# A change to a kernel

A Trainium2 kernel in Tile. Each change is traced through the code before it is run; then its result is given, and at the end why.

## The inputs

From the reference program:

~~~python
kernel_name = 'mk_adj_resnorm_d4_adj_64_d46c98'
~~~

The reference program's inputs, by name, type and shape:

~~~text
x: float32 [3327, 64]
adj: float32 [3327, 3327]
L0_gnn_W: float32 [64, 128]
L1_gnn_weight: float32 [64, 64]
L1_gnn_bias: float32 [64]
L2_gnn_W: float32 [128, 64]
L2_gnn_b: float32 [64]
L3_gnn_weight: float32 [64, 64]
L3_gnn_bias: float32 [64]
~~~

## The kernel

This version passes the check below. Parts that the changes do not touch are left out, as marked.

~~~python
from contextlib import ExitStack
import concourse.bass as bass
import concourse.tile as tile
from concourse import mybir
from concourse._compat import with_exitstack
from concourse.masks import make_identity
FP = mybir.dt.float32
BF = mybir.dt.bfloat16
FR = mybir.dt.float32r
I32 = mybir.dt.int32
U16 = mybir.dt.uint16
U8 = mybir.dt.uint8
AF = mybir.ActivationFunctionType
ALU = mybir.AluOpType
AX = mybir.AxisListType
PSUM = bass.MemoryType.PSUM
N = 3327
P = 128
NB = 26
NP = NB * P
D = 64
CH = 832
HC = CH // 2
NCH = NP // CH
ORDER = (0, 3, 1, 2)
GROUPS = {0: (0, 6), 3: (20, 26), 1: (6, 13), 2: (13, 20)}
ORDER2 = (2, 3, 1, 0)
GROUPS2 = {2: (13, 19), 3: (19, 26), 1: (7, 13), 0: (0, 7)}
GB = 7
PAIRS = [0, 1, 2, 3, 4, 5, 10, 11, 12, 6, 7, 8, 9]
EARLY = 9
LN_EPS = 1e-5
MIN_NORM = 1e-15
MAP_MIN = 1e-15
TANH_CLIP = 1.0 - 1e-5
N0 = 0.25
C1, C2, C3 = 0.666678, 0.39892487, 0.31451103
LN_SHIFT = 40
RSQRT_MAGIC = 1597463007.0
S_FAR = 60.0
F3 = -0.40563387
FD = -1.39663527
FB = 0.04357218
FG = 1.76325574
NEAR_SS = S_FAR * LN_EPS / (1.0 - S_FAR / D) if S_FAR < D else 1e30
MAX_NEIGH = 100
LN2 = 0.6931471805599453
LATE_RANKS = 3
LATE_LAG = 2
L0_SPILL = 6
L0_LAG = 3
L1_ENGINES = "GVGGGV"
L1_AHEAD = 6
L1_LAST = 4
L1_GROUP = 2
OWN1_AT = 3
EPILOGUE1_AT = 7
OWN2_AT = 10
LATE_AT = 3
ORDER3 = (2, 1, 0, 3)
EARLY3 = (7, 8, 9, 10, 11, 12, 4, 5, 6)
LATE3 = (0, 1, 2, 3)
AHEAD3 = (4, 5)
L3_AMONG = {2: (3, 5, 7, 9, 11, 12), 3: (1, 2, 3, 4, 5, 6, 7, 8, 9, 10, 11)}
L3_ENGINES = "SGSGSSGSGSSGSGSGSG" + "SGSGSG" + "SSSSSSSSSSSS" + "SG" * 8
L3_FIRST = 2
M16 = 9
BITS_AHEAD = 2
BITS_AHEAD_WIDE = 6
@with_exitstack
def four_gnn_layers_kernel(
    ctx: ExitStack,
    tc: tile.TileContext,
    x: bass.AP,
    xt: bass.AP,
    adjt: bass.AP,
    w0t: bass.AP,
    w1: bass.AP,
    b1: bass.AP,
    w2: bass.AP,
    b2: bass.AP,
    w3: bass.AP,
    b3: bass.AP,
    out: bass.AP,
):
    nc = tc.nc
    const = ctx.enter_context(tc.tile_pool(name="const", bufs=1))
    nodes = ctx.enter_context(tc.tile_pool(name="nodes", bufs=1))
    small = ctx.enter_context(tc.tile_pool(name="small", bufs=2))
    adjp = ctx.enter_context(tc.tile_pool(name="adjp", bufs=4))
    yp = ctx.enter_context(tc.tile_pool(name="yp", bufs=2))
    w0 = const.tile([D, 2, D], FP, name="w0")
    nc.scalar.dma_start(out=w0, in_=w0t.rearrange("(t k) f -> k t f", t=2))
    ident = const.tile([P, P], FP, name="ident")
    make_identity(nc, ident)
    basis = const.tile([D, D], FP, name="basis")
    nc.gpsimd.memset(basis, -1.0 / 56)
    nc.gpsimd.affine_select(
        out=basis, in_=basis, compare_op=ALU.not_equal, fill=55.0 / 56, base=0,
        pattern=[[-1, D]], channel_multiplier=1,
    )
    nc.gpsimd.memset(basis[0:1, :], 0.125)
    nc.gpsimd.memset(basis[:, 0:1], 0.125)
    def issue_after(ins, other):
        tc.add_manual_dep(
            ins.ins, other.ins.name,
            mybir.DependencyInfo(mybir.DependencyClass.NoSync, mybir.DependencyReason.DATA),
            reason="order",
        )
    def turn(t, dst, behind=None):
        m = const.tile([P, 2], FP, name="turn_m", bufs=2)[0 : t.shape[0], :]
        issued = nc.vector.tensor_reduce(m[:, 0:1], t, axis=AX.X, op=ALU.add)
        if behind is not None:
            issue_after(issued, behind)
        nc.vector.scalar_tensor_tensor(
            m[:, 1:2], m[:, 0:1], -0.125, t[:, 0:1], op0=ALU.mult, op1=ALU.add
        )
        nc.vector.tensor_scalar(m[:, 1:2], m[:, 1:2], 1.0 / 7, None, op0=ALU.mult)
        nc.vector.tensor_scalar(dst[:, 1:D], t[:, 1:D], m[:, 1:2], None, op0=ALU.add)
        return nc.vector.tensor_scalar(dst[:, 0:1], m[:, 0:1], 0.125, None, op0=ALU.mult)
    nc.vector.tensor_add(w0[:, 0, :], w0[:, 0, :], ident[0:D, 0:D])
    w0r = const.tile([D, 2, D], FP, name="w0r")
    for k in range(2):
        turned = turn(w0[:, k, :], w0r[:, k, :])
    w1s = const.tile([D, D], FP, name="w1s")
    w2s = const.tile([D, 2, D], FP, name="w2s")
    w3s = const.tile([P, D], FP, name="w3s")
    b2s = const.tile([1, D], FP, name="b2s")
    bias = {name: const.tile([P, 1, D], FP, name=f"bias_{name}") for name in ("b1", "b3")}
    def load_weights():
        nc.sync.dma_start(out=w1s, in_=w1)
        nc.sync.dma_start(out=w2s, in_=w2.rearrange("(t k) f -> k t f", t=2))
        for h in range(2):
            nc.sync.dma_start(out=w3s[h * D : (h + 1) * D, :], in_=w3)
        nc.sync.dma_start(out=b2s, in_=b2.partition_broadcast(1))
        nc.sync.dma_start(out=bias["b1"][:, 0, :], in_=b1.partition_broadcast(P))
        nc.sync.dma_start(out=bias["b3"][:, 0, :], in_=b3.partition_broadcast(P))
    sign = const.tile([P, 1], FP, name="sign")
    nc.gpsimd.memset(sign, 1.0)
    nc.gpsimd.memset(sign[0:1, :], -1.0)
    nc.gpsimd.memset(sign[D : D + 1, :], -1.0)
    exp_bias = const.tile([P, 1], FP, name="exp_bias")
    nc.gpsimd.memset(exp_bias, 0.5 * LN_SHIFT * 0.6931471805599453)
    ln_eps = const.tile([P, 1], FP, name="ln_eps")
    nc.gpsimd.memset(ln_eps, LN_EPS)
    far_bias = const.tile([P, 1], FP, name="far_bias")
    nc.gpsimd.memset(far_bias, FB - 0.5)
    tri = const.tile([P, P], BF, name="tri")
    nc.gpsimd.memset(tri, -1.0)
    nc.gpsimd.affine_select(
        out=tri, in_=tri, compare_op=ALU.is_gt, fill=0.0, base=0,
        pattern=[[-1, P]], channel_multiplier=1,
    )
    nc.gpsimd.affine_select(
        out=tri, in_=tri, compare_op=ALU.not_equal, fill=float(MAX_NEIGH), base=0,
        pattern=[[-1, P]], channel_multiplier=1,
    )
    nc.gpsimd.memset(tri[:, P - 1 : P], -1.0)
    minus = const.tile([P, P], BF, name="minus")
    nc.gpsimd.memset(minus, -1.0)
    minus_last = const.tile([P, 1], FP, name="minus_last")
    last_bias = const.tile([P, 1], FP, name="last_bias")
    for t, value in ((minus_last, -1.0), (last_bias, 200.0)):
        nc.gpsimd.memset(t, 0.0)
        nc.gpsimd.affine_select(
            out=t, in_=t, compare_op=ALU.not_equal, fill=value, base=1 - P,
            pattern=[[0, 1]], channel_multiplier=1,
        )
    nothing = const.tile([P, 1], FP, name="nothing")
    deg = const.tile([P, NB], FP, name="deg")
    ones = const.tile([P, 1], FP, name="ones")
    nc.gpsimd.memset(ones, 1.0)
    real = const.tile([P, NB], FP, name="real")
    nc.gpsimd.memset(real, 1.0)
    nc.gpsimd.affine_select(
        out=real, in_=real, compare_op=ALU.is_ge, fill=0.0, base=N - 1,
        pattern=[[-P, NB]], channel_multiplier=-1,
    )
    near = const.tile([P, NB], FP, name="near_nodes")
    n_near = const.tile([1, 1], I32, name="n_near")
    om = const.tile([P, NB], FP, name="om")
    scale1 = const.tile([P, NB], FP, name="scale1")
    scale2 = const.tile([P, NB], FP, name="scale2")
    w1r = const.tile([D, D], FP, name="w1r")
    wl1 = const.tile([P, D + 2], FP, name="wl1")
    wl2 = const.tile([P, 2 * D], FP, name="wl2")
    nc.gpsimd.memset(wl1, 0.0)
    nc.gpsimd.memset(wl2, 0.0)
    rank = nodes.tile([P, NCH - 1, NB, CH], U8, name="rank")
    xr = nodes.tile([P, NB, D], FP, name="xr")
    nc.gpsimd.memset(xr[:, :, 0:1], 0.0)
    sums = nodes.tile([P, NP], FP, name="sums")
    xu = nodes.tile([P, NB, D + 2], FP, name="xu")
    uw = nodes.tile([P, 2, NP], FP, name="uw")
    ut, wt = uw[:, 0, :], uw[:, 1, :]
    twice = nodes.tile([P, GB, 2, D], FP, name="twice")
    last_a = nodes.tile([P, CH], FP, name="last_a")
    last_more = nodes.tile([P, CH], U8, name="last_more")
    y_last = nodes.tile([P, GB, D], FP, name="y_last")
    ss_last = nodes.tile([P, GB], FP, name="ss_last")
    x3 = xu[:, :, 0:D]
    last_rank = uw.rearrange("p t n -> p (t n)").bitcast(U8)[:, 0 : NB * CH]
    last_rank = last_rank.rearrange("p (b i) -> p b i", b=NB)
    def load_adj(c, jp, t=None):
        if isinstance(t, list):
            for k in range(2):
                nc.sync.dma_start(out=t[k], in_=adjt[c, 2 * jp + k])
            return t
        if t is None:
            t = adjp.tile([P, 2, CH], FP, name="adj", tag="adj")
        nc.sync.dma_start(out=t, in_=adjt[c, 2 * jp : 2 * jp + 2].rearrange("b p i -> p b i"))
        return t
    class Banks:
        def __init__(self, stack, name):
            self.pool = stack.enter_context(tc.tile_pool(name=name, bufs=1, space=PSUM))
            self.turns = [0, 1, 2]
        def pair(self, which=None):
            if which is None:
                which = self.turns.pop(0)
                self.turns.append(which)
            return self.pool.tile([P, 2, 512], FP, name=f"two{which}", tag=f"two{which}")
        def short(self):
            which = self.turns.pop(0)
            self.turns.insert(1, which)
            return self.pair(which)
        def one(self, which):
            return self.pool.tile([P, 512], FP, name=f"one{which}", tag=f"one{which}")
    def per_block(t, nb, width):
        if len(t.shape) == 3:
            t = t.rearrange("p t c -> p (t c)")
        return t[:, 0 : nb * width].rearrange("p (b f) -> p b f", f=width)
    def col(t, nb, width=D):
        return t[:, 0:nb].unsqueeze(2).to_broadcast([P, nb, width])
    def blocks_of(c, groups=GROUPS):
        return (*groups[c], groups[c][1] - groups[c][0])
    class Work:
        def __init__(self, nb, bank=None):
            self.nb, self.bank, self.tiles = nb, bank, {}
        def __call__(self, name):
            in_psum = ("root", "ss", "s", "a")
            if self.bank is None or name not in in_psum:
                if name not in self.tiles:
                    self.tiles[name] = small.tile([P, GB], FP, name=name, tag=name)
                return self.tiles[name][:, 0 : self.nb]
            k = GB * (D + in_psum.index(name))
            return self.bank[:, k : k + self.nb]
# ... lines 247 to 274 left out
    def all_of(steps):
        while True:
            try:
                next(steps)
            except StopIteration as end:
                return end.value
    def step(steps, behind):
        issued = next(steps, None)
        if issued is None:
            return False
        if behind is not None:
            for ins in issued if isinstance(issued, list) else [issued]:
                issue_after(ins, behind)
        return True
    def sum_of_squares(y, nb, s, alone=False, sq=None, made=None):
        width = y.shape[2]
        if sq is None:
            sq = small.tile([P, GB, D], FP, name="sq", tag="sq", bufs=1)
        if alone:
            nc.vector.tensor_mul(sq[:, 0:nb, 0:width], y, y)
        else:
            squares = nc.scalar.activation(sq[:, 0:nb, 0:width], y, AF.Square)
            if made is not None:
                made.append(squares)
        return nc.vector.tensor_reduce(s, sq[:, 0:nb, 0:width], axis=AX.X, op=ALU.add)
    def variance(s, work):
        v = work("var")
        return v, nc.vector.tensor_scalar(v, s, 1.0 / D, LN_EPS, op0=ALU.mult, op1=ALU.add)
    def deviation(s, work):
        return rsqrt(variance(s, work)[0], work)
    def table_root(s, work, behind=None):
        y, h = work("root"), work("part")
        issued = nc.scalar.activation(y, s, AF.Abs_reciprocal_sqrt, bias=ln_eps, scale=1.0 / D)
        if behind is not None:
            issue_after(issued, behind)
        nc.vector.scalar_tensor_tensor(h, s, D * LN_EPS, y, op0=ALU.add, op1=ALU.mult)
        nc.vector.tensor_mul(h, h, y)
        nc.vector.scalar_tensor_tensor(y, h, -3.0 * D, y, op0=ALU.add, op1=ALU.mult)
        return y
    def table_norm(s, work):
        y, h = work("root"), work("part")
        nc.scalar.activation(y, s, AF.Abs_reciprocal_sqrt)
        nc.vector.tensor_mul(h, s, y)
        nc.vector.tensor_mul(h, h, y)
        nc.vector.scalar_tensor_tensor(h, h, -10.0 / 3, h, op0=ALU.add, op1=ALU.mult)
        nc.vector.scalar_tensor_tensor(y, h, 5.0, y, op0=ALU.add, op1=ALU.mult)
        return y
    def node_tile(name):
        return yp.tile([P, GB, D], FP, name=name, tag="y")
    def keep_sums(c, acc, row, both=False):
        for h in range(2):
            issued = (nc.vector.tensor_copy if both and h == 0 else nc.scalar.copy)(
                sums[row : row + D, bass.ds(c * CH + h * HC, HC)], acc[h * D : (h + 1) * D, 0:HC]
            )
            if h == 0:
                first = issued
        return first
    def halves(t):
        return t.rearrange("p (h c) -> p h c", h=2)
    def aggregate_pair(acc, x, a2, jp, first, last, behind=None):
        for k in (1, 0):
            a = a2[k] if isinstance(a2, list) else a2[:, k, :]
            for h in range(2):
                issued = nc.tensor.matmul(
                    acc[h * D : (h + 1) * D, 0:HC], lhsT=x[:, 2 * jp + k, 0:D],
                    rhs=a[:, bass.ts(h, HC)],
                    start=(first and k == 1), stop=(last and k == 0),
                )
                if behind is not None:
                    issue_after(issued, behind)
        return issued
    class Ranks:
        def __init__(self, rank, mp, masked):
            self.rank, self.mp, self.masked, self.after = rank, mp, masked, None
        def mask(self, jp, a2):
            mask = self.mp.tile([P, 2, CH], U16, name="mask", tag="m16").bitcast(BF)
            if isinstance(a2, list):
                for k, a in enumerate(a2):
                    issued = nc.vector.tensor_scalar(
                        mask[:, k, :], a, 0.0, None, op0=ALU.not_equal
                    )
            else:
                issued = nc.vector.tensor_scalar(mask, a2, 0.0, None, op0=ALU.not_equal)
            self.masked.append([self, jp, mask, False])
            carry(self.masked)
            return issued
    class Places:
        def __init__(self, banks):
            self.banks, self.turn = banks, 0
        def zero(self):
            t = self.free()
            self.turn = 2 - self.turn
            return t
        def one(self):
            return self.banks.pair(1)
        def free(self):
            return self.banks.pair(self.turn)
    def carry(masked):
        if not masked or masked[0][3]:
            return
        ranks, _, mask, _ = masked[0]
        masked[0][3] = True
        if ranks.after is not None:
            last = mask[P - 32 : P, 1, :]
            ranks.carried = nc.vector.scalar_tensor_tensor(
                halves(last), ranks.after[P - 32 : P, :, 0:HC], minus_last[P - 32 : P, :],
                halves(last), op0=ALU.mult, op1=ALU.add,
            )
    def count(masked, places, left=0, behind=None):
        issued = None
        while len(masked) > left:
            ranks, jp, mask, _ = masked.pop(0)
            counts = [places.zero(), places.one()]
# ... lines 388 to 405 left out
    def last_rows(chunks):
        shape = [len(chunks) * NB, CH]
        a, more = last_a[0 : shape[0], :], last_more[0 : shape[0], :]
        nc.gpsimd.memset(more, 200.0)
# ... lines 410 to 418 left out
    def sums0(c, bank):
# ... lines 420 to 427 left out
        rd = small.tile([P, GB], FP, name="rd", tag="rd")
# ... lines 429 to 476 left out
    def finish0(c, bank):
        y, ss = yield from sums0(c, bank)
        yield from features0(c, y, ss, Work(blocks_of(c)[2]), True)
    def transposes0(c, place, behind=None, aside=False, k0=0, k1=GB):
        b0, _, nb = blocks_of(c)
        k1 = min(k1, nb)
        t1 = place if len(place.shape) == 2 else place.rearrange("p t c -> p (t c)")
        for k in range(k0, k1):
            issued = nc.tensor.transpose(
# ... lines 486 to 492 left out
    with ExitStack() as l0s:
        banks = Banks(l0s, "l0psum")
        l0 = l0s.enter_context(tc.tile_pool(name="l0", bufs=1))
        mp = l0s.enter_context(tc.tile_pool(name="l0m", bufs=L0_SPILL + 3))
        places = Places(banks)
        x0w = l0.tile([P, NB, D], FP, name="x0w")
# ... lines 499 to 512 left out
        def later_weights(behind):
            w1h = const.tile([D, D], FP, name="w1h")
            turn(w1s, w1h, behind)
            b1s = const.tile([P, D], FP, name="b1s")
# ... lines 517 to 536 left out
            for t in (w3s, bias["b3"][:, 0, :]):
                mean = const.tile([P, 1], FP, name="mean")[0 : t.shape[0], :]
# ... lines 539 to 541 left out
        def load_xt(cols):
            nc.sync.dma_start(out=ut[0:D, cols], in_=xt[:, cols])
        heads = {12: (24, 26), 11: (20, 24), 9: (13, 20), 6: (6, 13), 2: (0, 6)}
        first = GROUPS[3][0] * P
        load_xt(slice(first, NP))
        loaded = {jp: load_adj(ORDER[0], jp) for jp in (12, 11, 10)}
        load_xt(slice(0, first))
        masked, issued, counted, side = [], None, None, None
        for n, c in enumerate(ORDER):
# ... lines 551 to 554 left out
            for jp in reversed(range(NB // 2)):
                owned = None
                if n == 0 and jp in heads:
                    owned = own_features(*heads[jp], issued if jp < 11 else None)
                a2 = loaded.pop(jp) if n == 0 and jp in loaded else load_adj(c, jp)
                issued = aggregate_pair(
                    acc, x0w, a2, jp, jp == NB // 2 - 1, jp == 0, counted or owned
# ... lines 562 to 567 left out
                counted = count(masked, places, left, issued)
                if side is not None and jp < NB // 2 - 1:
                    on_array = jp == NB // 2 - 2
                    if not step(side, (counted or issued) if on_array else mask if ranks else None):
                        side = None
                        transposes0(ORDER[n - 1], places.free(), counted or issued, True)
                        if n == NCH - 1:
                            nc.scalar.activation(nothing, wt[:, GROUPS[ORDER[n - 1]][0] * P].unsqueeze(1), AF.Tanh)
                if n == 0 and jp == 7:
                    load_weights()
                if n == 0 and jp == 2:
                    later_weights(mask)
            keep_sums(c, acc, 0, n == NCH - 1)
            assert side is None
            if n < NCH - 1:
                side = finish0(c, banks.one(n % 2))
            else:
                last_group = all_of(sums0(c, banks.one(n % 2)))
        first_pairs = [
            load_adj(ORDER[0], PAIRS[k], sums[:, bass.ts(k, 2 * CH)].rearrange(
                "p (b i) -> p b i", b=2
            ))
# ... lines 590 to 592 left out
        nearest = small.tile([P, 1], FP, name="nearest", tag="nearest")
        nc.vector.tensor_reduce(nearest, near, axis=AX.X, op=ALU.add)
        vote = banks.one(NCH % 2)
        nc.tensor.matmul(vote[0:1, 0:1], lhsT=nearest, rhs=ones, start=True, stop=True)
        nc.vector.tensor_copy(n_near, vote[0:1, 0:1])
    def adj_pairs(there):
        for c in ORDER:
            for jp in PAIRS:
                yield c, jp, there.pop(0) if there else load_adj(c, jp)
    def finish1(c, y, work):
        in_steps = c != ORDER[-1]
# ... lines 604 to 622 left out
    def layer1_far(banks):
        with tc.tile_pool(name="l1w", bufs=1) as wp:
            def tile_p():
                return wp.tile([P, CH], FP, name="p", tag="p", bufs=4)
            def tile_s():
                return wp.tile([P, CH], FP, name="s", tag="s", bufs=L1_AHEAD + 3)
            def far_v(c, jb, after):
                v = banks.pair()
                for h in range(2):
                    rows = slice(h * D, (h + 1) * D)
                    issued = nc.tensor.matmul(
                        v[:, h, 0:HC], lhsT=wt[rows, bass.ts(jb, P)],
                        rhs=ut[rows, bass.ds(c * CH + h * HC, HC)], start=True, stop=True,
                    )
                    if after is not None:
                        issue_after(issued, after)
                return v[:, :, 0:HC], issued
# ... lines 640 to 647 left out
                    def last():
                        return nc.vector.scalar_tensor_tensor(
                            halves(s), v, FG, halves(p), op0=ALU.add, op1=ALU.mult
                        )
# ... lines 652 to 656 left out
            def far_aggregate(jb, s, acc, first, last, after):
                for h in range(2):
                    issued = nc.tensor.matmul(
                        acc[h * D : (h + 1) * D, 0:HC], lhsT=xu[:, jb, 0:D],
                        rhs=s[:, bass.ts(h, HC)], start=first, stop=last,
                    )
                    if after is not None and h == 0:
                        issue_after(issued, after)
                return issued
            def keep1(c, acc):
                keep_sums(c, acc, D)
                last = c == ORDER[-1]
                for h in range(2) if last else range(1):
                    cols = bass.ds(c * CH + h * HC, HC) if last else bass.ts(c, CH)
                    (nc.vector if last else nc.gpsimd).tensor_mul(
                        sums[0:D, cols], sums[D : 2 * D, cols], ut[D : 2 * D, cols]
                    )
            def own1(c, bank, ks, after):
                b0, b1_, nb = blocks_of(c)
                for k in ks:
                    if k < nb:
                        issued = nc.tensor.matmul(
                            per_block(bank, nb, D)[:, k, :], lhsT=ut[0:D, bass.ts(b0 + k, P)],
                            rhs=w1r, start=True, stop=True,
                        )
                        issue_after(issued, after)
            def epilogue1(c, bank, which, after=None):
# ... lines 684 to 693 left out
                u = small.tile([P, GB], FP, name="u1", tag="u1")
# ... lines 695 to 697 left out
                z = wp.tile([P, GB, D], FP, name="z1", tag="z")[:, 0:nb, :]
# ... lines 699 to 713 left out
            pairs = adj_pairs(first_pairs)
            waiting, last, side, total, summed, kept = [], None, None, NCH * NB, None, {}
            for start in range(0, total + L1_AHEAD, L1_GROUP):
                group = range(start, start + L1_GROUP)
                made = []
                for i in group:
                    if i < total:
                        if i % 2 == 0:
                            c, jp, a2 = next(pairs)
                            if c == ORDER[-1] and jp in PAIRS[EARLY:]:
                                kept[jp] = a2
                        jb = 2 * jp + i % 2
# ... lines 726 to 729 left out
                for i in group:
                    p_issued, next_last = None, None
                    if made:
                        k, jb, v, a = made.pop(0)
                        assert k == i
                        engine = L1_ENGINES[i % len(L1_ENGINES)] if i < total - L1_LAST else "V"
                        s, next_last, p_issued = far_factors(v, a, engine)
                        waiting.append((jb, s))
# ... lines 738 to 742 left out
                    if i == total - 1:
                        loading = load_ahead2(lambda k: tile_p() if k < 4 else tile_s())
                        loaded2 = next(loading)
                    if late is not None and i >= LATE_AT and not step(late, p_issued):
                        late = None
                        late_at = i
                    if late is None and i in (late_at, late_at + 2):
                        k0, k1 = (0, 4) if i == late_at else (4, GB)
                        transposes0(ORDER[-1], banks.one(1), v_issued, False, k0, k1)
                    n, j = divmod(i - L1_AHEAD, NB)
                    if n > 0 and OWN1_AT <= j + 1 < OWN1_AT + 4:
                        if j + 1 == OWN1_AT:
                            own = banks.one((n - 1) % 2)
                        k = 2 * (j + 1 - OWN1_AT)
                        own1(ORDER[n - 1], own, (k, k + 1), v_issued)
                    if n > 0 and j + 1 == EPILOGUE1_AT:
                        side = epilogue1(ORDER[n - 1], own, None)
                        step(side, v_issued)
                    elif side is not None and not step(
                        side, p_issued if p_issued is not None else issued
                    ):
                        side = None
                for i in group:
                    n, j = divmod(i - L1_AHEAD, NB)
                    if n < 0 or n >= NCH:
                        continue
                    if j == 0:
# ... lines 770 to 779 left out
    def layer1_near():
# ... lines 781 to 783 left out
        with tc.tile_pool(name="l1", bufs=1) as l1, tc.tile_pool(
            name="l1w", bufs=2
        ) as wp, tc.tile_pool(name="l1y", bufs=1) as yp, tc.tile_pool(
            name="l1pair", bufs=2, space=PSUM
        ) as pp, tc.tile_pool(name="l1acc", bufs=1, space=PSUM) as accp, tc.tile_pool(
            name="l1ep", bufs=2, space=PSUM
        ) as epp:
            xn = xu
            lden = l1.tile([D + 2, NP], FP, name="lden")
            rhs1, ld2 = ut[0 : D + 2, :], wt[0 : D + 2, :]
            for c in ORDER:
# ... lines 795 to 797 left out
                s = small.tile([P, GB], FP, name="s", tag="s")
# ... lines 799 to 803 left out
                xb = yp.tile([P, GB, D + 2], FP, name="xb", tag="m1")
# ... lines 805 to 807 left out
                for k0 in range(0, nb, 4):
                    kn = min(4, nb - k0)
                    cols = bass.ds((b0 + k0) * P, kn * P)
                    t1 = epp.tile([P, 512], FP, name="t1", tag="ep")
                    t2 = epp.tile([P, 512], FP, name="t2", tag="ep")
# ... lines 813 to 821 left out
            def pair_norms(c, jb, h):
                den = wp.tile([P, HC], FP, name="den", tag="den")
                d2 = wp.tile([P, HC], FP, name="d2", tag="d2")
                cols = bass.ds(c * CH + h * HC, HC)
                pd = pp.tile([P, 512], FP, name="pd", tag="pd")
                pn = pp.tile([P, 512], FP, name="pn", tag="pn")
# ... lines 828 to 835 left out
                p = wp.tile([P, HC], FP, name="p", tag="p")
                nc.gpsimd.tensor_mul(p, d2, den)
                q = wp.tile([P, HC], FP, name="q", tag="q")
                nc.scalar.activation(q, p, AF.Ln, scale=float(2.0**LN_SHIFT))
                return den, d2, p, q
            def pair_factors(den, d2, p, q):
                nc.scalar.activation(q, q, AF.Exp, bias=exp_bias, scale=-0.5)
                t = wp.tile([P, HC], FP, name="t", tag="t")
                nc.scalar.activation(t, q, AF.Square)
                nc.vector.tensor_mul(t, t, p)
                nc.vector.scalar_tensor_tensor(q, t, -3.0, q, op0=ALU.add, op1=ALU.mult)
                nc.vector.scalar_tensor_tensor(d2, d2, -0.5, q, op0=ALU.mult, op1=ALU.mult)
                nc.vector.tensor_scalar_min(den, d2, TANH_CLIP)
                return den, q, p, t
            def aggregate(jb, h, n, q, p, t, a, acc, first, last):
# ... lines 851 to 853 left out
                z = wp.tile([P, HC], FP, name="z", tag="z", bufs=1)
                nc.scalar.activation(z, n, AF.Square)
                s = wp.tile([P, HC], FP, name="s", tag="s")
# ... lines 857 to 860 left out
                near = wp.tile([P, HC], U8, name="near", tag="near")
# ... lines 862 to 868 left out
            def epilogue1(c):
# ... lines 870 to 873 left out
                pm = epp.tile([P, 512], FP, name="pm", tag="ep")
# ... lines 875 to 879 left out
                m = yp.tile([P, GB, D + 2], FP, name="m1", tag="m1")[:, 0:nb, :]
                nc.scalar.copy(m, pm)
                u = small.tile([P, GB], FP, name="u1", tag="u1")
                xm = small.tile([P, GB], FP, name="xm", tag="xm")
# ... lines 884 to 895 left out
                aggt = yp.tile([D, GB * P], FP, name="aggt", tag="xm")
                for k0 in range(0, nb, 4):
                    kn = min(4, nb - k0)
                    pt = epp.tile([P, 512], FP, name="pt", tag="ep")
# ... lines 900 to 902 left out
                pv = per_block(epp.tile([P, 512], FP, name="pv", tag="ep"), nb, D)
# ... lines 904 to 912 left out
            for c in ORDER:
                acc = accp.tile([P, 2, 512], FP, name="acc1", tag="acc")
                normed, factored = None, None
                steps = [(2 * jp + k, h) for jp in PAIRS for k in range(2) for h in range(2)]
                for i in range(len(steps) + 2):
                    last = factored
                    factored = normed and pair_factors(*normed)
                    normed = pair_norms(c, *steps[i]) if i < len(steps) else None
                    if last:
                        jb, h = steps[i - 2]
                        if (i - 2) % 4 == 0:
                            a2 = next(pairs)[2]
                        aggregate(
                            jb, h, *last, a2[:, jb % 2, bass.ts(h, HC)], acc, i - 2 < 2,
                            i - 2 >= len(steps) - 2,
                        )
                for h in range(2):
# ... lines 930 to 934 left out
    def half_of(t, k):
        return t[:, bass.ts(k, 2 * CH)].rearrange("p (b i) -> p b i", b=2)
    def load_ahead2(more):
        def load(k, t):
            return load_adj(ORDER2[0], PAIRS[k], t)
        loaded = [load(k, half_of(*t)) for k, t in enumerate(((ut, 0), (wt, 0), (wt, 1)))]
        yield loaded
        places = [[more(2 * i + k) for k in range(2)] for i in range(4)]
        loaded += [load(3 + k, t) for k, t in enumerate((*places, half_of(ut, 1)))]
        yield
        loaded.append(load(8, half_of(ut, 0)))
    def begin2(banks, loading, loaded, behind):
        next(loading)
        acc = banks.pair(banks.turns[0])[:, 0, :]
        rows = last_rows([(c, rank[:, c]) for c in ORDER2 if c != LATE_RANKS])
        next(rows)
        for i in range(EARLY):
            aggregate_pair(acc, xr, loaded[i], PAIRS[i], i == 0, False, behind)
            if i == 0:
                all_of(loading)
        return acc, rows
    def layers_2_and_3(banks, acc, done, rows, there):
        with tc.tile_pool(name="l2m", bufs=M16) as mp, tc.tile_pool(name="late", bufs=1) as late:
            parts = late.tile([P, NB, 2 * D], FR, name="parts")
            def prologue2(c, behind):
                b0, b1_, nb = blocks_of(c, GROUPS2)
                cols = bass.ds(b0 * P, nb * P)
                pt = banks.pair(2).rearrange("p t c -> p (t c)")
                for k in range(nb):
                    issued = nc.tensor.transpose(pt[0:D, bass.ts(k, P)], xr[:, b0 + k, :], ident)
                    issue_after(issued, behind)
                nc.scalar.copy(sums[0:D, cols], pt[0:D, 0 : nb * P])
                nc.gpsimd.memset(sums[0:1, cols], 1.0)
                x2 = twice[:, 0:nb, 0, :]
                m = small.tile([P, GB], FP, name="x2_m", tag="x2_m")
                xs = xr[:, b0:b1_, 1:D]
                issued = nc.vector.tensor_reduce(m[:, 0:nb], xs, axis=AX.X, op=ALU.add)
                if c == ORDER2[0]:
                    issue_after(issued, done)
                nc.vector.tensor_scalar(x2[:, :, 0], m[:, 0:nb], 0.125, None, op0=ALU.mult)
                nc.vector.tensor_scalar(m[:, 0:nb], m[:, 0:nb], -1.0 / 56, None, op0=ALU.mult)
                issued = nc.vector.tensor_tensor(x2[:, :, 1:D], xs, col(m, nb, D - 1), op=ALU.add)
                return x2, issued
            def epilogue2(c, x2, behind=None):
                b0, b1_, nb = blocks_of(c, GROUPS2)
                work, alone, table = Work(nb), c == ORDER2[-1], c == ORDER2[0]
                pb = per_block(banks.pair(2), nb, 2 * D)
                for k in range(nb):
                    issued = nc.tensor.matmul(
                        pb[:, k, :], lhsT=sums[:, bass.ts(b0 + k, P)], rhs=wl2, start=True, stop=True
                    )
                    if behind is not None:
                        issue_after(issued, behind)
                y = node_tile("y2")[:, 0:nb, :]
                nc.vector.tensor_tensor(y, pb[:, :, D : 2 * D], col(scale2[:, b0:b1_], nb), op=ALU.mult)
                nc.vector.tensor_tensor(y, y, pb[:, :, 0:D], op=ALU.add)
                nc.vector.tensor_scalar_max(y, y, 0.0)
                ss = work("ss")
                sum_of_squares(y, nb, ss, alone)
                m = small.tile([P, GB], FP, name="ln_m", tag="ln_m")
                nc.vector.tensor_reduce(m[:, 0:nb], y, axis=AX.X, op=ALU.add)
                nc.vector.tensor_scalar(m[:, 0:nb], m[:, 0:nb], 1.0 / D, None, op0=ALU.mult)
                aside = nc.vector if alone else nc.gpsimd
                aside.tensor_tensor(y, y, col(m, nb), op=ALU.subtract)
                nc.vector.tensor_scalar_max(ss, ss, 1e-24)
                r, k = (table_norm(ss, work), 0.375) if table else (rsqrt(ss, work), 1.0)
                nc.vector.scalar_tensor_tensor(y, y, k, col(r, nb), op0=ALU.mult, op1=ALU.mult)
                aside.tensor_add(y, y, x2)
                ss = work("ss")
                summed.append(sum_of_squares(y, nb, ss, alone))
                r, k = (table_root(ss, work), -0.5 / D) if table else (deviation(ss, work), 1.0)
                copy = nc.vector.tensor_copy if alone else nc.scalar.copy
                for k0, k1 in ((0, 3), (3, nb)) if alone else ((0, nb),):
                    xs = x3[:, b0 + k0 : b0 + k1, :]
                    first = nc.vector.scalar_tensor_tensor(
                        xs, y[:, k0:k1, :], k, col(r[:, k0:k1], k1 - k0), op0=ALU.mult, op1=ALU.mult
                    )
                    if k0 > 0:
                        issue_after(first, issued)
                    hi, lo = (parts[:, b0 + k0 : b0 + k1, bass.ts(i, D)] for i in range(2))
                    copy(hi, xs)
                    issued = nc.vector.tensor_sub(lo, xs, hi.bitcast(FP))
                xs = x3[:, b0:b1_, :]
                aside.tensor_tensor(
                    xs, xs, bias["b3"].to_broadcast([P, nb, D]), op=ALU.add
                )
                return issued
            acc3, begun, bits_of, bits_made, ranks_of, issued3 = {}, set(), {}, [], {}, []
            summed = []
            held = {"m16": [], "adj": []}
            def free(tag, count):
                owners, bufs = held[tag], {"m16": M16, "adj": 4}[tag]
                turns = range(len(owners) - bufs, len(owners) - bufs + count)
                return all(t < 0 or owners[t] < len(issued3) for t in turns)
            def hold(tag, k):
                held[tag].append(k)
            def expand(behind=None):
                k = len(bits_made)
                if k >= len(pieces):
                    return False
                c, jp = pieces[k]
                engine = L3_ENGINES[k]
                whole = k >= wide and free("adj", 1)
                narrow = (engine == "G") + 2 * (not whole)
                if narrow and not free("m16", narrow):
                    return False
                bits_made.append(k)
                src = last_rank if c == LATE_RANKS else rank[:, c]
                src = src[:, 2 * jp : 2 * jp + 2, :]
                if engine == "G":
                    exponents = mp.tile([P, 2, CH], U16, name="exponents", tag="m16")
                    hold("m16", k)
                    issued = nc.vector.tensor_scalar(exponents, src, 128.0, None, op0=ALU.mult)
                    if behind is not None:
                        issue_after(issued, behind[engine])
                        behind[engine] = issued
                if whole:
                    t = adjp.tile([P, 2, CH], FR, name="bits", tag="adj")
                    hold("adj", k)
                    made = [(t, slice(0, 2))]
                    bits_of[k] = [t[:, b, :] for b in range(2)]
                else:
                    bits_of[k] = [mp.tile([P, CH], FR, name="bits", tag="m16") for _ in range(2)]
                    hold("m16", k), hold("m16", k)
                    made = [(t, b) for b, t in enumerate(bits_of[k])]
                for t, b in made:
                    if engine == "G":
                        nc.gpsimd.tensor_scalar(
                            t, exponents[:, b, :].bitcast(BF), 1.0, 1.0, op0=ALU.mult, op1=ALU.mult
                        )
                    else:
                        issued = nc.scalar.activation(
                            t, src[:, b, :], AF.Exp, bias=-127.0 * LN2, scale=LN2
                        )
                        if k == last_widened and b != 0:
                            nc.scalar.activation(nothing, ones, AF.Abs_reciprocal_sqrt)
                        if behind is not None:
                            issue_after(issued, behind[engine])
                            behind[engine] = issued
                return True
            def piece(k, behind=None):
                if not acc3:
                    for which in range(2):
                        two = banks.pair(which)
                        acc3[ORDER3[which]] = [two[:, h, :] for h in range(2)]
                    last = {"G": ranks_of[LATE_RANKS].carried, "S": ranks_of[LATE_RANKS].made}
                    held["m16"] += [1] * 2 * len(AHEAD3)
                    for _ in range(L3_FIRST):
                        expand(last)
                    step(late_rows, last["G"])
                    all_of(late_rows)
                while len(bits_made) < k + 1 + (BITS_AHEAD_WIDE if k >= wide else BITS_AHEAD):
                    if not expand():
                        break
                c, jp = pieces[k]
                if c not in acc3:
                    if c == ORDER3[2]:
                        acc3[c] = [banks.one(h) for h in range(2)]
                    else:
                        two = banks.pair(2)
                        acc3[c] = [two[:, h, :] for h in range(2)]
                bits, last = bits_of.pop(k), jp == LATE3[-1]
                for b in range(2):
                    for h in range(2):
                        issued = nc.tensor.matmul(
                            acc3[c][h][:, 0:HC],
                            lhsT=parts[:, 2 * jp + b, :],
                            rhs=bits[b][:, bass.ts(h, HC)],
                            start=(c not in begun and b == 0),
                            stop=(last and b == 1),
                        )
                        if behind is not None:
                            issue_after(issued, behind)
                begun.add(c)
                issued3.append(k)
                return issued
            def keep_sums3(c):
                for h in range(2):
                    (nc.scalar.copy if h else nc.vector.tensor_copy)(
                        sums[:, bass.ds(c * CH + h * HC, HC)], acc3[c][h][:, 0:HC]
                    )
            def epilogue3(b0, b1_, bank, behind, made):
                nb = b1_ - b0
                pt = per_block(bank, nb, D)
                for k in range(nb):
                    issued = nc.tensor.matmul(
                        pt[:, k, :], lhsT=sums[:, bass.ts(b0 + k, P)], rhs=w3s,
                        start=True, stop=True,
                    )
                    if behind is not None:
                        issue_after(issued, behind)
                y = node_tile("y3")[:, 0:nb, :]
                nc.vector.scalar_tensor_tensor(
                    y, pt, float(2.0 ** (127 - MAX_NEIGH)), x3[:, b0:b1_, :],
                    op0=ALU.mult, op1=ALU.add,
                )
                work = Work(nb)
                ss = work("ss")
                held["adj"].append(-1)
                o = adjp.tile([P, 2, CH], FP, name="o", tag="adj").rearrange("p t c -> p (t c)")
                o = o[:, 0 : 2 * GB * D].rearrange("p (b f) -> p b f", f=D)
                sum_of_squares(y, nb, ss, sq=o[:, GB : 2 * GB, :], made=made)
                yield
                if any(bank is last for last in acc3[ORDER3[-1]]):
                    r, k = table_root(ss, work, made[-1]), -0.5 / D
                else:
                    r, k = deviation(ss, work), 1.0
                o = o[:, 0:nb, :]
                nc.vector.scalar_tensor_tensor(o, y, k, col(r, nb), op0=ALU.mult, op1=ALU.mult)
                full = min(b1_, N // P)
                nc.sync.dma_start(
                    out=out[b0 * P : full * P, :].rearrange("(c p) d -> p c d", p=P),
                    in_=o[:, 0 : full - b0, :],
                )
                if full < b1_:
                    nc.sync.dma_start(out=out[full * P : N, :], in_=o[0 : N - full * P, nb - 1, :])
            early, wide = ORDER3[0:2], sum(map(len, L3_AMONG.values()))
            pieces = [(c, jp) for jp in EARLY3 for c in early]
            pieces += [(c, jp) for c in ORDER3[2:] for jp in EARLY3]
            left3 = len(pieces)
            last_widened = max(k for k, engine in enumerate(L3_ENGINES) if engine == "S")
            pieces += [(c, jp) for c in ORDER3 for jp in LATE3]
            ahead = [half_of(wt, k) for k in range(2)] + [
                [mp.tile([P, CH], FP, name="a1", tag="m16") for _ in range(2)] for _ in range(2)
            ]
            ahead = {
                (1, k): load_adj(ORDER2[1], NB // 2 - 1 - k, t) for k, t in enumerate(ahead)
            }
            k, made = 0, None
            for n, c in enumerate(ORDER2):
                if n > 0:
                    acc = banks.one(n % 2)
                if c == LATE_RANKS:
                    places, masked = Places(banks), []
                    ranks = ranks_of[c] = Ranks(last_rank, mp, masked)
                    order = list(reversed(range(NB // 2)))
                else:
                    ranks, order = None, PAIRS
                counted = None
                for i, jp in enumerate(order):
                    if n == 0 and i < EARLY:
                        continue
                    if n == 0 and jp in there:
                        a2 = there.pop(jp)
                    elif (n, i) in ahead:
                        a2 = ahead.pop((n, i))
                    else:
                        a2 = load_adj(c, jp)
                    issued = aggregate_pair(acc, xr, a2, jp, i == 0, i == NB // 2 - 1, counted)
                    if n == 1 and i == 0:
                        made = epilogue2(ORDER2[0], x2, issued)
                        ready = x3[:, GROUPS2[ORDER2[0]][0], 0:1]
                        nc.scalar.activation(nothing, ready, AF.Exp, scale=0.0)
                    if ranks:
                        mask = ranks.mask(jp, a2)
                        for k3 in AHEAD3 if i == NB // 2 - 1 else ():
                            t = [mp.tile([P, CH], FP, name="a1", tag="m16") for _ in range(2)]
                            ahead[n + 1, k3] = load_adj(ORDER2[n + 1], PAIRS[k3], t)
                        counted = count(masked, places, min(LATE_LAG, jp), issued)
                    if i == OWN2_AT:
                        x2, based = prologue2(c, issued)
                        if n == 0:
                            step(rows, based)
                            all_of(rows)
                    if i in L3_AMONG.get(n, ()):
                        counted = piece(k, issued)
                        k += 1
                if ranks:
                    late_rows = last_rows([(c, last_rank)])
                    next(late_rows)
                copied = keep_sums(c, acc, D, n > 0)
                if made is not None and n > 0:
                    issue_after(copied, made)
                if n > 0:
                    made = epilogue2(c, x2)
            while k < left3:
                piece(k)
                k += 1
            for n in range(NCH + 1):
                for i in range(len(LATE3)):
                    if n < NCH:
                        issued = piece(k)
                        k += 1
                    if n > 0 and i == (1 if n < NCH else 0):
                        c = ORDER3[n - 1]
                        b0, b1_, nb = blocks_of(c, GROUPS2)
                        halves3 = ((b0, b0 + 3), (b0 + 3, b1_)) if n == NCH else ((b0, b1_),)
                        made, ends = [], []
                        for half, blocks in enumerate(halves3):
                            ends.append(epilogue3(
                                *blocks, acc3[c][half], issued if n < NCH else None, made
                            ))
                            next(ends[-1])
                        for end in ends:
                            all_of(end)
                if n < NCH:
                    keep_sums3(ORDER3[n])
    some_near = nc.values_load(n_near[0:1, 0:1], min_val=0, max_val=NP)
    with tc.If(some_near == 0) as cmp:
        with ExitStack() as arm:
            banks = Banks(arm, "psum_far")
            layers_2_and_3(banks, *layer1_far(banks))
    with cmp.Else():
        done = layer1_near()
        with ExitStack() as arm:
            banks = Banks(arm, "psum_near")
            with tc.tile_pool(name="l2a_near", bufs=8) as more:
                loading = load_ahead2(lambda k: more.tile([P, CH], FP, name="ahead", tag="ahead"))
                acc, rows = begin2(banks, loading, next(loading), None)
            layers_2_and_3(banks, acc, done, rows, {})
def kernel(**inputs):
    import numpy as _np
    import concourse.bacc as _bacc
    import concourse.tile as _tile
    from concourse import mybir as _mybir
    from concourse.bass_utils import run_bass_kernel_spmd as _run
    x = _np.asarray(inputs["x"])
    adj = _np.asarray(inputs["adj"])
    xp = _np.zeros((NP, D), x.dtype)
    xp[:N] = x
    adjt = _np.zeros((NP, NP), adj.dtype)
    adjt[:N, :N] = adj.T
    given = {
        "x": xp,
        "xt": xp.T,
        "adjt": adjt.reshape(NB, P, NCH, CH).transpose(2, 0, 1, 3),
        "w0t": _np.asarray(inputs["L0_gnn_W"]).T,
        "w1": inputs["L1_gnn_weight"],
        "b1": inputs["L1_gnn_bias"],
        "w2": inputs["L2_gnn_W"],
        "b2": inputs["L2_gnn_b"],
        "w3": inputs["L3_gnn_weight"],
        "b3": inputs["L3_gnn_bias"],
    }
    nc = _bacc.Bacc("TRN2", target_bir_lowering=False, num_devices=1)
    arrays, args = {}, []
    for name, a in given.items():
        a = _np.ascontiguousarray(a)
        arrays[f"in_{name}_dram"] = a
        args.append(
            nc.dram_tensor(
                f"in_{name}_dram", a.shape, _mybir.dt.from_np(a.dtype), kind="ExternalInput"
            ).ap()
        )
    args.append(nc.dram_tensor("out_0_dram", (N, D), FP, kind="ExternalOutput").ap())
    with _tile.TileContext(nc) as tc:
        four_gnn_layers_kernel(tc, *args)
    r = _run(nc, [arrays], core_ids=[0])
    return r.results[0]["out_0_dram"]
~~~

## The check

Each version is built for the chip and then run in the instruction-level simulator with its race detector on. The run must end, and the outputs must be finite and agree with the reference within bounds. A version can fail by a data race, a semaphore race, a deadlock, NaN or inf, wrong values, a read of memory that it has not written, or a refusal by the build. The simulator fills memory that was never written with NaN and refuses most reads of bytes that still belong to an earlier tile. Tile gives a tile its slot at its first write; tiles of one tag take their slots in the order in which the code first writes them, while other ready work may be reordered; a deadlock over slots is found when the kernel is built. The race detector takes semaphore waits and drains, with what follows from them, as order. Queue order serves between TensorE's matmuls and transposes, except in the row-tile case below; on another engine it does not order a compute instruction's write after an earlier compute instruction's read, whatever the distance. It also counts as data races, when nothing orders them, two engines on one PSUM bank and 32-partition quadrant, reads included; two matmuls from different row tiles of one tiling mode into one bank and quadrant; and two Pool instructions in which different Q7 cores both read or both write the same 16 partitions, the cores being counted from each operand's start partition. A wait on an engine's compute instruction covers its earlier compute instructions. Most reads of SBUF or PSUM bytes last written under another tensor's name are refused, padding included.

## Change 1, to the kernel above

~~~diff
--- before.py
+++ after.py
@@ -62,11 +62,12 @@
 LATE3 = (0, 1, 2, 3)
 AHEAD3 = (4, 5)
 L3_AMONG = {2: (3, 5, 7, 9, 11, 12), 3: (1, 2, 3, 4, 5, 6, 7, 8, 9, 10, 11)}
-L3_ENGINES = "SGSGSSGSGSSGSGSGSG" + "SGSGSG" + "SSSSSSSSSSSS" + "SG" * 8
+L3_ENGINES = "SGSGSSGSGSSGSGSGSG" + "SGSGSG" + "SSSGSSSSSSSS" + "SG" * 8
 L3_FIRST = 2
 M16 = 9
 BITS_AHEAD = 2
-BITS_AHEAD_WIDE = 6
+BITS_AHEAD_WIDE = 8
+LEAD3 = 3
 @with_exitstack
 def four_gnn_layers_kernel(
     ctx: ExitStack,
@@ -1083,7 +1084,8 @@
                         expand(last)
                     step(late_rows, last["G"])
                     all_of(late_rows)
-                while len(bits_made) < k + 1 + (BITS_AHEAD_WIDE if k >= wide else BITS_AHEAD):
+                ahead3 = BITS_AHEAD if k < wide - LEAD3 else BITS_AHEAD_WIDE
+                while len(bits_made) < k + 1 + ahead3:
                     if not expand():
                         break
                 c, jp = pieces[k]
@@ -1180,6 +1182,9 @@
                         a2 = ahead.pop((n, i))
                     else:
                         a2 = load_adj(c, jp)
+                    if n == NCH - 1 and i == NB // 2 - 4:
+                        for later in range(i + 1, NB // 2):
+                            ahead[n, later] = load_adj(c, order[later])
                     issued = aggregate_pair(acc, xr, a2, jp, i == 0, i == NB // 2 - 1, counted)
                     if n == 1 and i == 0:
                         made = epilogue2(ORDER2[0], x2, issued)
~~~

### Trace

1. The diff, hunk by hunk.
 - `L3_ENGINES[27]` goes from S to G. The length stays 18+6+12+16 = 52.
 - `BITS_AHEAD_WIDE` goes from 6 to 8, and `LEAD3 = 3` is new.
 - `piece` takes the wide lead from `wide - LEAD3`. This touches tags `m16` (9 slots) and `adj` (4 slots).
 - In the last round (n=3), at i = 13-4 = 9, the adjacency pairs for i = 10, 11, 12 are loaded early into `adj` and kept in `ahead[3, i]`.

2. Keys and data of the early loads. For n=3, c=0 and `order` is `PAIRS`, so `load_adj(c, order[later])` fetches the pair that `a2 = load_adj(c, jp)` would have fetched. `elif (n, i) in ahead` then pops (3,10), (3,11) and (3,12). The earlier keys are (1,0), (1,1), (2,4), (2,5), so none collides.

3. Are there slots for four live pairs? Pair 9 is loaded just before, so 9–12 fill all four. The load of 12 needs pair 8 released, and its `aggregate_pair` precedes on TensorE. No `bits` tile of tag `adj` exists yet: `whole` needs k >= wide = 6+11 = 17, and through piece 13 only k up to 15 is made. The loads complete.

4. Piece 14 (n=3, i=9): 14 < 17-3 is false, so the target is 14+1+8 = 23. The `m16` ledger, starting with four owners of 1, reaches length 43 after k=15.
 - k=16 (S) needs turns 34, 35, owners 12, 13, both below 14: made.
 - k=17 (G), 18 (S), 19 (G), 20 (S) are whole; exponents use turns 36 and 37, owner 13.
 - k=21 finds `adj` owner 17 not issued and `m16` owner 15 not issued, so `expand` returns False and the loop breaks.

5. Is there a cycle over `adj`? The ledger omits the loads, so bits 17–20 really wait for pairs 9, 10, 11, 12. TensorE's path to those is piece 14, aggregate 10, transposes, piece 15, aggregate 11, piece 16, aggregate 12. Pieces 14–16 use `m16` bits, all written before 17. Bits 18 and 20 may hold ScalarE until aggregate 12, and with it the copy in `prologue2` at i=10. That copy only frees `two2`, next claimed by `epilogue2` after aggregate 12. The Pool memset behind bits 19 feeds the same epilogue. No TensorE work before aggregate 12 awaits either.

6. Do pieces 14–16 depend on something late? Their `parts` blocks (jp 5 and 6) belong to group 1, written by `epilogue2` at n=2, which the code places before round 3, so ahead of the held bits. That closes the cycle question.

7. Does every piece find its bits, or could `bits_of.pop(k)` fail? By the ledger:
 - Piece 15 makes nothing. Piece 16 makes 21 and 22 narrow, on owners 14, 14, 15 and 15, 15.
 - Piece 17 makes nothing. Piece 18 makes 23 whole and 24 narrow; 19 makes 25; 20 makes 26; 21 makes 27 whole with exponents on turn 46, owner 19.
 - Pieces 22, 23 make 28, 29 narrow; 24 makes 30 and 31; 25 makes 32; 26, 27, 28 make 33, 34, 35; 29, 30, 31 make 36, 37, 38.
 - Piece 32 makes none; 33 to 36 make 39 to 42; 38 makes 43 and 44; 40 makes 45 and 46; 42 to 46 make 47 to 51.
 Bits always exist before use.

8. Real slots against the ledger afterwards. All loads now precede bits 17, so later `adj` tiles follow the ledger exactly. Bits 23 reuse bits 17's slot once piece 17 is issued. The `o` tile after piece 41 falls on bits 40, after piece 45 on bits 45, and after piece 49 on bits 47; all are already issued.

9. Piece 27 on G: c = `ORDER3[2:]` second = 3, so `src` is `last_rank`, as it is for G pieces 49 and 51. VectorE writes `exponents` in full; `nc.gpsimd.tensor_scalar` reads SBUF and writes all of `t`. The Trainium skill bars GpSimd from PSUM, which is not involved. `last_widened` stays 50, so the table preload does not move.

10. PSUM: `acc3[0]` still takes `one0` and `one1` at piece 18, after round 3's `keep_sums`. Widening moves no matmul and no accumulator claim.

11. Unseen helpers (`rsqrt`, `last_rows`) are untouched. The riskiest access is bits 18–20 written into slots of pairs still to be aggregated; it closes because aggregates 10–12 need nothing produced behind those writes. No failing line was found, so a pass is forecast.

Verdict before the run: it passes the check (chance of passing: 86 in 100).

### Result

The version passed the check.

## Why change 1 passed

A near version deadlocked:

~~~text
DeadlockException: Deadlock detected!
Tile adj_3959 (needed by I-3960, InstDMACopy from kernel.py::212) is waiting for a slot of tag 'adj' (without tag= or offset=, a tile's tag is its name) of pool 'adjp' (bufs=4); all of that tag's slots are held by bits_3945, bits_3947, bits_3951, bits_3953.
Tile one1_4078 (needed by I-4080, InstMatmult from kernel.py::1101) is waiting for a slot of tag 'one1' (without tag= or offset=, a tile's tag is its name) of pool 'psum_far' (bufs=1); all of that tag's slots are held by one1_3806.
[cut]
~~~

From that version to this one:

~~~diff
--- before.py
+++ after.py
@@ -1183,4 +1183,7 @@
                     else:
                         a2 = load_adj(c, jp)
+                    if n == NCH - 1 and i == NB // 2 - 4:
+                        for later in range(i + 1, NB // 2):
+                            ahead[n, later] = load_adj(c, order[later])
                     issued = aggregate_pair(acc, xr, a2, jp, i == 0, i == NB // 2 - 1, counted)
                     if n == 1 and i == 0:
~~~

The place most likely to break is `piece(14)`, called in the last layer-2 round (n=3, i=9). `k < wide - LEAD3` is 14 < 14, so the target becomes 14+1+8 = 23. Bits 17 to 20 are then made whole, each with `t = adjp.tile(..., tag="adj")` in a pool of four.

In the near version only the added `if` block is missing. Pairs i = 10, 11, 12 were still unloaded at that moment. Its message shows `adj_3959`, needed by a DMA copy, waiting while four `bits` tiles hold every `adj` slot; these are likely bits 17 to 20, with `adj_3959` the load for i=10. Those bits are released only by pieces 17 to 20: piece 17 adds into the accumulator of piece 15, which `issue_after` puts behind `aggregate_pair` for i = 10, and that needs the load; pieces 18 to 20 need `one1`, which the round's accumulator still holds. `one1_4078` waiting on `one1_3806` fits the same cycle: the round's accumulator, `banks.one(1)`, cannot finish, so `acc3` cannot take it.

Here `ahead[n, later] = load_adj(c, order[later])` writes the three loads at i=9, before piece 14. The rule, stated in the check above and consistent with the message, is that tiles of one tag get slots in the written order of their first writes. The bits therefore wait for aggregates 9 to 12, which need none of them.

On a chip. No chip run of this version is shown, and a pass in the simulator leaves that open.

The trace in hindsight. Step 5 decided it, with steps 3 and 4: loads 9–12 fill the slots first, and bits 17–20 queue behind them.

Step 6 says "`parts` blocks (jp 5 and 6) belong to group 1". False for one block: jp 6 is blocks 12 and 13, and block 13 is in `GROUPS2[2]`, (13, 19), written by `epilogue2` at n=1. That is earlier still, so the conclusion holds.

Step 5 says the copy "only frees `two2`". It also writes `sums`, which `epilogue2` reads as `lhsT`; that too comes after aggregate 12.

The recount of the ledger in steps 4, 7 and 8 agrees. The pass settles the slot-cycle doubt; no step's conclusion rested on a left-out line.

To carry over. When a change makes tiles earlier under a tag shared with loads, list the tag's first writes in code order and, where those tiles can hold all of the tag's slots, check that no load written later is needed before one of them can be released.
